# A change to a kernel

A Trainium2 kernel in raw Bass. Each change is traced through the code before it is run; then its result is given, and at the end why.

## The inputs

From the reference program:

~~~python
kernel_name = 'mk_flamingo_gated_d2_seqx_r8_d5ea69'
~~~

The reference program's inputs, by name, type and shape:

~~~text
x: float32 [64, 64, 128]
ctx_1024: float32 [64, 64, 128]
g_xattn: float32 [2]
g_ffn: float32 [2]
L0_xattn_wq_w: float32 [128, 1024]
L0_xattn_wq_b: float32 [1024]
L0_xattn_wk_w: float32 [128, 1024]
L0_xattn_wk_b: float32 [1024]
L0_xattn_wv_w: float32 [128, 1024]
L0_xattn_wv_b: float32 [1024]
L0_xattn_mk: float32 [1, 128, 1024]
L0_xattn_mv: float32 [1, 128, 1024]
L0_xattn_wo_w: float32 [1024, 128]
L0_xattn_wo_b: float32 [128]
L0_ffn_Wqkv: float32 [6, 128, 3072]
L0_ffn_q_scale: float32 [6, 64]
L0_ffn_k_scale: float32 [6, 64]
L0_ffn_Wo: float32 [6, 1024, 128]
L0_ffn_ln_g: float32 [6, 128]
L0_ffn_ln_b: float32 [6, 128]
L0_ffn_W1: float32 [6, 128, 682]
L0_ffn_b1: float32 [6, 682]
L0_ffn_W2: float32 [6, 341, 128]
L0_ffn_b2: float32 [6, 128]
L1_xattn_w_kv: float32 [128, 256]
L1_xattn_w_q: float32 [128, 128]
L1_xattn_w_la: float32 [128, 16]
L1_xattn_w_proj: float32 [128, 128]
L1_xattn_b_proj: float32 [128]
L1_xattn_att_weight: float32 [1]
L1_ffn_gate_w: float32 [8, 128]
L1_ffn_gate_bias: float32 [8]
L1_ffn_w1: float32 [8, 128, 128]
L1_ffn_w3: float32 [8, 128, 128]
L1_ffn_w2: float32 [8, 128, 128]
L1_ffn_sw1: float32 [256, 128]
L1_ffn_sw3: float32 [256, 128]
L1_ffn_sw2: float32 [128, 256]
~~~

## The kernel

This version passes the check below. Parts that the changes do not touch are left out, as marked.

~~~python
from contextlib import ExitStack
import concourse.bass as bass
from concourse import mybir
P = 128
B, S, D = 64, 64, 128
BT = P // S
NT = B // BT
H, DK = 16, 64
HP = H // 2
INNER = H * DK
MEM = 128
DEPTH = 6
WINDOW = 32
FI = int(D * 4 * 2 / 3)
FBLK = [(0, P), (P, P), (2 * P, FI - 2 * P)]
FT = 2
NF = NT // FT
L1H, L1D = 16, 8
NE = 8
NEX = NE + 2
MT = 4
NM = NT // MT
NB = 8
QK_SCALE = 8.0
START = 16
MASKED = -1e30
EPS = 1e-5
ALU = mybir.AluOpType
ACT = mybir.ActivationFunctionType
# ... lines 30 to 33 left out
AX = mybir.AxisListType.X
CONSTS = {}
# ... lines 36 to 40 left out
NCONST = _at
def build(nc, x, ctx, g_xattn, g_ffn, wq_w, wq_b, wk_w, wk_b, wv_w, wv_b, mk, mv, wo_w, wo_b,
# ... lines 43 to 45 left out
    with ExitStack() as stack:
        def sb(name, shape, dt=F32):
            return stack.enter_context(nc.sbuf_tensor(name, shape, dt))
        sems = {}
        def sem(name):
            if name not in sems:
                sems[name] = stack.enter_context(nc.semaphore(name))
            return sems[name]
        X = sb("X", [P, NT, D])
        Y = sb("Y", [P, NT, D])
        CT = sb("CT", [P, NT, D])
        K = sb("K", [P, NCONST])
        def const(name):
            a, n = CONSTS[name]
            return K[:, a:a + n]
# ... lines 61 to 101 left out
        G = sb("G", [P, NT, NE])
        xs = sb("xs", [P, 2, D])
        xcT = sb("xcT", [P, 2, P])
        big = sb("big", [P, 2, HP, 2, P])
        kT = sb("kT", [P, HP, P])
        V = sb("V", [P, 2, HP * DK])
# ... lines 108 to 116 left out
        pj = [stack.enter_context(nc.psum_tensor(f"pj{i}", [P, 512], F32)) for i in range(2)]
        pt_ = stack.enter_context(nc.psum_tensor("turn", [P, 512], F32))
        sc = stack.enter_context(nc.psum_tensor("sc", [P, 1024], F32))
        pp = stack.enter_context(nc.psum_tensor("pp", [P, 512], F32))
        po = [stack.enter_context(nc.psum_tensor(f"po{i}", [P, 512], F32)) for i in range(2)]
# ... lines 122 to 125 left out
        U = [[bq[:, 1024 + 512 * i:1536 + 512 * i] for i in range(4)], [qn[:, i, :] for i in range(4)]]
# ... lines 127 to 133 left out
        ssc = sb("ssc", [P, 32])
        xh = sb("xh", [P, 32])
        ny = sb("ny", [P, 2, 32])
        nw = sb("nw", [P, 32])
# ... lines 138 to 152 left out
        def bc(ap, n):
            return ap.unsqueeze(len(ap.shape)).broadcast_to(list(ap.shape) + [n])
        def pbc(ap, n=P):
            return ap.partition_broadcast(n)
        s_ld = sem("loaded")
        loads = [0]
        ATT_LOADS = 4 * 16
        FFN_LOADS = (1 + 1 + 1 + 1 + 2 + 3 * 2) * 16
# ... lines 161 to 165 left out
        def expert_T(k, ex):
            return eT[k][:, ex, :] if ex < NE else sT[:, (1, 3, 2).index(k), ex - NE, :]
        def expert_natural(k, ex):
            return (dict(zip((1, 3, 2), (wst1, wst3, wst2)))[k][:, ex, :] if ex < NE
                    else sst[:, (1, 3, 2).index(k), ex - NE, :])
        TURNS = [(k, ex) for k in (1, 3, 2) for ex in range(NEX)]
        TURN4 = [TURNS[i:i + 4] for i in range(0, len(TURNS), 4)]
        L1HALF = L1H // 2
        def by_head(v):
            return v.rearrange("p (j t) -> p j t", t=S)
        def h8(buf, i, h):
            return buf[:, i, L1HALF * h:L1HALF * h + L1HALF]
        l_e1 = [[e[:, 2 * i + h, :] for h in range(2)] for i in range(2)]
        l_e2 = [[qn[:, 2 * i + h, :] for h in range(2)] for i in range(2)]
        l_km = [bq[:, 1024 * i:1024 * i + 1024].rearrange("p (b j t) -> p b j t", b=BT, t=S) for i in range(2)]
# ... lines 181 to 188 left out
        l_o2, l_os, l_oT = oT[:, 4, :], oT[:, 5, :], oT[:, 6, :]
# ... lines 190 to 194 left out
        l_c1 = sb("l_c1", [P, 2, L1H])
        l_r2 = sb("l_r2", [P, L1H])[:, :]
        def l_heads(v):
            return v.rearrange("p (k a d) -> p k a d", a=2, d=L1D)
        def l_pairs(v):
            return v.rearrange("p (k a) -> p k a", a=2)
# ... lines 201 to 205 left out
        block = stack.enter_context(nc.Block())
        def past_waits(eng, name):
            eng.sem_inc(sem(name), 1)
        def reaches(eng, name, count):
            if not (isinstance(count, int) and count <= 0):
                eng.wait_ge(sem(name), count)
        def pipeline(eng, n, body, base=0, stages=2):
            def tile(k):
                return base + k, k
            for k in range(stages - 1):
                body(*(tile(k - s) if s <= k else None for s in range(stages)))
            rounds = (n - stages + 1) // 2
            with eng.Fori(0, rounds) as i:
                for k in range(stages - 1, stages + 1):
                    body(*((i * 2 + base + (k - s), i * 2 + (k - s)) for s in range(stages)))
            for k in range(stages - 1 + 2 * rounds, n + stages - 1):
                body(*(tile(k - s) if k - s < n else None for s in range(stages)))
        class Tile:
            def __init__(self, g, t, par, half):
                self.g, self.t, self.par, self.half = g, t, par, half
        def stream(eng, n, body, base, hbase, stages, slots=2):
            def tile(k):
                return Tile(base + k, k, k % slots, hbase + k // slots)
            for k in range(stages - 1):
                body(*(tile(k - s) if s <= k else None for s in range(stages)))
            rounds = (n - stages + 1) // slots
            with eng.Fori(0, rounds) as i:
                for k in range(stages - 1, stages - 1 + slots):
                    body(*(Tile(i * slots + base + (k - s), i * slots + (k - s), (k - s) % slots, i + hbase + (k - s) // slots)
                           for s in range(stages)))
            for k in range(stages - 1 + slots * rounds, n + stages - 1):
                body(*(tile(k - s) if k - s < n else None for s in range(stages)))
        def head_start(eng, *names):
            for name in names:
                eng.sem_inc(sem(name), START)
        def past(eng, name, count):
            eng.wait_ge(sem(name), count + START)
        @block.sync
        def _(sp):
            def load(dst, src):
                sp.dma_start(dst, src, allow_slow_non_contiguous=True).then_inc(s_ld, 16)
# ... lines 247 to 273 left out
            def attention_weights(l):
                if l:
                    past(sp, "d_wo", l * NT)
                sp.dma_start(wqkv[:, :], Wqkv[l, :, :]).then_inc(sem("att_loaded"), 16)
                sp.dma_start(wo[:, :, :], Wo[l, :, :].rearrange("(c p) n -> p c n", p=P)).then_inc(sem("att_loaded"), 16)
                sp.dma_start(qs[:, 0, :], pbc(q_scale[l, :])).then_inc(sem("att_loaded"), 16)
                sp.dma_start(qs[:, 1, :], pbc(k_scale[l, :])).then_inc(sem("att_loaded"), 16)
# ... lines 281 to 285 left out
                def fload(dst, src):
                    sp.dma_start(dst, src, allow_slow_non_contiguous=True).then_inc(sem("ffn_loaded"), 16)
# ... lines 288 to 296 left out
            def shifted(dst, src, name):
                sp.dma_start(dst[:, :, 0:64], src[:, :, 0:64]).then_inc(sem(name), 16)
                for bb in range(BT):
                    r = bb * S
                    sp.dma_start(dst[r + 1:r + S, :, 64:D], src[r:r + S - 1, :, 64:D]).then_inc(sem(name), 16)
            def attention_tile(g, t, par):
                sp.wait_ge(sem("y_ready"), g + 1)
                past_waits(sp, "went_on")
                past(sp, "d_xT", g - 1)
                past_waits(sp, "went_on")
                shifted(xsd[:, par:par + 1, :], Y[:, bass.ds(t, 1), :], "d_in%d" % par)
            def ffn_round(g, r, par):
                past(sp, "d_res", g * FT + FT)
                past_waits(sp, "went_on")
                past(sp, "f_xn", g - 1)
                past_waits(sp, "went_on")
                shifted(xsf[:, par, :, :], Y[:, bass.ds(r * FT, FT), :], "f_in%d" % par)
            def both_slots(first, n, body, base):
                with sp.Fori(0, (n - first) // 2) as i:
                    for par in range(2):
                        body(i * 2 + (base + first + par), i * 2 + (first + par), par)
            def x_tile(t, par):
                past(sp, "x_T", t - 1)
                past_waits(sp, "went_on")
                sp.dma_start(xsx[:, par, 0:1, :], Y[:, bass.ds(t, 1), :]).then_inc(sem("x_in%d" % par), 16)
                sp.dma_start(xsx[:, par, 1:2, :], CT[:, bass.ds(t, 1), :]).then_inc(sem("x_in%d" % par), 16)
# ... lines 323 to 344 left out
            def l_tile(t, par):
                past(sp, "l_T", t - 1)
                past_waits(sp, "went_on")
                sp.dma_start(xsx[:, par, 0:1, :], Y[:, bass.ds(t, 1), :]).then_inc(sem("l_in%d" % par), 16)
                sp.dma_start(xsx[:, par, 1:2, :], CT[:, bass.ds(t, 1), :]).then_inc(sem("l_in%d" % par), 16)
# ... lines 350 to 353 left out
            for m in range(NM):
                sp.wait_ge(sem("m_out"), m + 1)
                sp.dma_start(od[:, m * MT:m * MT + MT, :], X[:, m * MT:m * MT + MT, :]).then_inc(sem("stored"), 16)
            sp.wait_ge(sem("stored"), 16 * NM)
        NLOAD = 26 * 16
        @block.gpsimd
        def _(pool):
            def rsqrt_many(n):
                pool.wait_ge(sem("n_var"), n)
                nc.gpsimd.tensor_scalar(var[:, :], var[:, :], EPS, None, ALU.add).then_inc(sem("n_eps"), 1)
                pool.wait_ge(sem("n_eps"), n)
                nc.gpsimd.tensor_tensor(rstd[:, :], var[:, :], nhalf, ALU.pow).then_inc(sem("n_rstd"), 1)
            nc.gpsimd.memset(l_half[:, 0:2], 0.5)
            nc.gpsimd.memset(l_half[:, 2:4], 0.5 / S)
            nc.gpsimd.memset(l_la[:, :], 0.0).then_inc(sem("l_la0"), 1)
            head_start(pool, "l_ga", "l_os", "l_km", "l_xb", "l_z", "x_p", "d_un", "d_pr", "d_add", "d_nt", "f_eps", "f_rstd")
            nc.gpsimd.memset(xsd[:, :, :], 0.0)
            nc.gpsimd.memset(xsf[:, :, :, :], 0.0).then_inc(sem("edge"), 1)
            pool.wait_ge(sem("edge"), 1)
            nc.gpsimd.memset(hT[64:96, :, 2, :], 1.0).then_inc(sem("hT_one"), 1)
            pool.wait_ge(sem("hT_one"), 1)
            pool.wait_ge(s_ld, NLOAD)
            rsqrt_many(1)
            def x_body(n, a, b, c):
                def probs(tile, s):
                    for par in range(2):
                        k = s * 2 + par
                        past(pool, "x_r", tile.g * 8 + (k + 1))
                        ev = x_e[k].rearrange("p (a t) -> p a t", a=2)
                        nc.gpsimd.tensor_tensor(ev, ev, bc(x_rc[:, k, :], 192), ALU.mult).then_inc(sem("x_p"), 1)
                if c:
                    probs(c, 2)
                    probs(c, 3)
                if b:
                    probs(b, 0)
                    probs(b, 1)
            stream(pool, NT, x_body, 0, 0, 4)
            rsqrt_many(2)
            pool.wait_ge(sem("n_y"), 2)
            def d_body(n, a, b, c):
                def unit(i):
                    if b:
                        if i == 0:
                            past(pool, "d_nt", b.g * 4 + 4)
                        uv = U[b.par][i].rearrange("p (h d) -> p h d", d=DK)
                        nc.gpsimd.tensor_tensor(uv, uv, bc(ny[:, b.par, 8 * i:8 * i + 8], DK), ALU.mult).then_inc(sem("d_un"), 1)
                def probs(p):
                    if c:
                        past(pool, "d_rc", c.g * 2 + (p + 1))
                        ev = e[:, p, :].rearrange("p (a t) -> p a t", t=S)
                        nc.gpsimd.tensor_tensor(ev, ev, bc(rc[:, p, 0:8], S), ALU.mult).then_inc(sem("d_pr"), 1)
                def turn_sum(i):
                    if a:
                        past(pool, "d_r", a.g * 4 + (i + 1))
                        nc.gpsimd.tensor_tensor(U[a.par][i], U[a.par][i], t2b[i % 2], ALU.add).then_inc(sem("d_add"), 1)
                unit(0)
                unit(1)
                unit(2)
                probs(0)
                unit(3)
                probs(1)
                for i in range(4):
                    turn_sum(i)
                if a:
                    y, w = ny[:, a.par, :], nw[:, :]
                    past(pool, "d_rn", a.g + 1)
                    nc.gpsimd.tensor_tensor(w, y, y, ALU.mult).then_inc(sem("d_nt"), 1)
                    past(pool, "d_nt", a.g * 4 + 1)
                    nc.gpsimd.tensor_tensor(w, w, ssc[:, :], ALU.mult).then_inc(sem("d_nt"), 1)
                    past(pool, "d_nt", a.g * 4 + 2)
                    past_waits(pool, "went_on")
                    nc.gpsimd.tensor_scalar(w, w, -0.5, 1.5, ALU.mult, ALU.add).then_inc(sem("d_nt"), 1)
                    past(pool, "d_nt", a.g * 4 + 3)
                    past(pool, "d_add", a.g * 4 + 4)
                    nc.gpsimd.tensor_tensor(y, y, w, ALU.mult).then_inc(sem("d_nt"), 1)
            def f_body(a, b, c, d):
                if a:
                    past(pool, "f_mv", a.g + 1)
                    nc.gpsimd.tensor_tensor(m2[:, 0:FT], var[:, 0:FT], const("eps")[:, 0:FT], ALU.add).then_inc(sem("f_eps"), 1)
                    past(pool, "f_eps", a.g + 1)
                    past(pool, "f_xn", a.g)
                    nc.gpsimd.tensor_tensor(rstd[:, 0:FT], m2[:, 0:FT], nhalf[:, 0:FT], ALU.pow).then_inc(sem("f_rstd"), 1)
            with pool.Fori(0, DEPTH) as l:
                stream(pool, NT, d_body, l * NT, l * (NT // 2), 4)
                stream(pool, NF, f_body, l * NF, l * (NF // 2), 4)
            rsqrt_many(3)
            pool.wait_ge(sem("n_y"), 3)
            def l_body(a, b, c, d, e_):
                if b:
                    k = b.par % 2
                    past(pool, "l_gs", b.g + 1)
                    nc.gpsimd.tensor_tensor(l_gm[:, k, :], l_gm[:, k, :], l_half[:, :], ALU.mult).then_inc(sem("l_g1"), 1)
                    pool.wait_ge(sem("l_g1"), b.g * 2 + 1)
                    nc.gpsimd.tensor_tensor(l_gm[:, k, 0:2], l_gm[:, k, 0:2], l_gm[:, k, 2:4], ALU.add).then_inc(sem("l_g1"), 1)
                    pool.wait_ge(sem("l_g1"), b.g * 2 + 2)
                    past(pool, "l_gr", b.g - 1)
                    past_waits(pool, "went_on")
                    nc.gpsimd.tensor_copy(l_gb[k].rearrange("p (b s) -> p b s", b=BT), bc(l_gm[:, k, 0:2], S)).then_inc(sem("l_ga"), 1)
                if e_:
                    past(pool, "l_t2", e_.g + 1)
                    past(pool, "l_oT", e_.g)
                    nc.gpsimd.tensor_tensor(l_os, l_o1[e_.par % 2], l_o2, ALU.add).then_inc(sem("l_os"), 1)
                if a:
                    past(pool, "l_kq", a.g + 1)
                    past(pool, "l_s", a.g - 1)
                    kk = l_kq[a.par % 2][:, 0, :].rearrange("p (b t) -> p b t", b=BT)
                    for bb in range(BT):
                        nc.gpsimd.tensor_tensor(l_km[a.par % 2][:, bb], kk[:, bb, :].unsqueeze(1).broadcast_to([P, L1HALF, S]),
                                                bc(const("headmask"), S), ALU.mult).then_inc(sem("l_km"), 1)
                if b:
                    nc.gpsimd.tensor_tensor(X[:, b.t, :], X[:, b.t, :], lpb[:, :], ALU.add).then_inc(sem("l_xb"), 1)
                if c:
                    k = c.par % 2
                    past(pool, "l_c1", c.g + 1)
                    for h in range(2):
                        past(pool, "l_T2", c.g * 2 - 3 + h)
                        nc.gpsimd.tensor_tensor(by_head(l_e2[k][h]), by_head(l_e1[k][h]), bc(l_c1[:, k, L1HALF * h:L1HALF * h + L1HALF], S), ALU.mult).then_inc(sem("l_z"), 1)
            nc.gpsimd.memset(l_vall, 0.0).then_inc(sem("zeroed"), 1)
            for par in range(2):
                pool.wait_ge(sem("zeroed"), par + 1)
                nc.gpsimd.memset(l_ones[par * 64:par * 64 + 64, :, 16 + par:17 + par], 1.0).then_inc(sem("zeroed"), 1)
            pool.wait_ge(sem("zeroed"), 3)
            pool.wait_ge(sem("l_la1"), 1)
# ... lines 477 to 480 left out
        def _(act):
# ... lines 482 to 492 left out
                def exps(s, par):
                    if b:
                        k = s * 2 + par
                        past(act, "x_m", b.g * 8 + (k + 1))
                        past(act, "x_t", b.g * 8 + (k - 7))
                        for a2 in range(2):
                            h = slice(a2 * 192, a2 * 192 + 192)
                            last = nc.scalar.activation(x_e[k][:, h], x_sc[s % 2][par][:, h], ACT.Exp,
                                                        bias=x_nm[:, k, a2:a2 + 1], accum_out=x_sm[:, k, a2:a2 + 1])
                        last.then_inc(sem("x_e"), 1)
                def turned(tile, s):
                    if tile:
                        past(act, "x_t", tile.g * 8 + (2 * s + 1))
                        past(act, "x_pv", tile.g * 4 + (s - 1))
                        nc.scalar.copy(x_pT[(s % 2) * 2], pp[:, 0:384]).then_inc(sem("x_c0"), 1)
# ... lines 508 to 530 left out
            def d_body(n, a, b, c):
                def square(i):
                    if a:
                        past(act, "d_ch", a.g * 4 + (i + 1))
                        past(act, "d_ss", a.g * 4 + (i - 1))
                        nc.scalar.activation(sqb[i % 2], pj[i % 2][:, :], ACT.Square).then_inc(sem("d_sq"), 1)
                def turned(i):
                    if b:
                        past(act, "d_tt", b.g * 4 + (i + 1))
                        if i == 0:
                            past(act, "d_s", b.g)
                        dst = (qT if i < 2 else kT)[:, (i % 2) * 4:(i % 2) * 4 + 4, :]
                        nc.scalar.copy(dst.rearrange("p h t -> p (h t)"), pt_[:, :]).then_inc(sem("d_tc"), 1)
                def probsT(p):
                    if c:
                        past(act, "d_pt", c.g * 2 + (p + 1))
                        if p == 0:
                            past(act, "d_pv", c.g)
                        nc.scalar.copy(pT[:, p, :], pp[:, :]).then_inc(sem("d_pc"), 1)
                def outT(a2):
                    if c:
                        if a2 == 0:
                            past(act, "d_pv", c.g + 1)
                            past(act, "d_wo", c.g)
                        ov = oT[:, :, :].rearrange("p (q a) t -> p a q t", a=2)[:, a2]
                        nc.scalar.copy(ov, po[a2][:, :].rearrange("p (q t) -> p q t", t=P)).then_inc(sem("d_oc"), 1)
                def values(bb):
                    if a:
                        past(act, "d_vp", a.g * 2 + (bb + 1))
                        if bb == 0:
                            past(act, "d_pv", a.g - 1)
                        nc.scalar.copy(Vd[a.par][:, bb, :], pj[bb][:, :]).then_inc(sem("d_vc"), 1)
                def exps(p):
                    if b:
                        past(act, "d_sub", b.g * 2 + (p + 1))
                        nc.scalar.activation(e[:, p, :], e[:, p, :], ACT.Exp).then_inc(sem("d_e"), 1)
# ... lines 567 to 581 left out
                if a:
                    past(act, "d_cl", a.g + 1)
                    nc.scalar.activation(xh[:, :], ssc[:, :], ACT.Ln).then_inc(sem("d_ln"), 1)
                outT(1)
                if a:
                    past(act, "d_ln", a.g + 1)
                    past(act, "d_un", a.g * 4 - 4)
                    nc.scalar.activation(ny[:, a.par, :], xh[:, :], ACT.Exp, scale=-0.5).then_inc(sem("d_rn"), 1)
                values(0)
                exps(0)
                values(1)
                exps(1)
            def f_body(a, b, c, d):
                def gelu(j):
                    if c:
                        n = FBLK[j][1]
                        past(act, "f_h", c.g * 3 + (j + 1))
                        past(act, "f_hT", c.g * 3 + (j - 2))
                        nc.scalar.activation(e[0:n, j, 0:256], f_hid[j][0:n, 0:256], ACT.Gelu, bias=fb1[0:n, 1, j:j + 1]).then_inc(sem("f_gl"), 1)
                gelu(0)
                gelu(1)
                if b:
                    past(act, "f_xnT", b.g + 1)
                    past(act, "f_h", b.g * 3 - 3)
                    nc.scalar.activation(kT[:, 2 * b.par:2 * b.par + 2, :].rearrange("p a t -> p (a t)"), pp[:, 0:2 * P], ACT.Identity, scale=fg[:, 0:1], bias=fg[:, 1:2]).then_inc(sem("f_xT"), 1)
                gelu(2)
# ... lines 608 to 616 left out
            def l_body(a, b, c, d, e_):
                def exp1(tile, h):
                    if tile:
                        past(act, "l_sb1", tile.g * 2 + (h + 1))
                        v = l_e1[tile.par % 2][h]
                        nc.scalar.activation(v, v, ACT.Exp, scale=L1D ** -0.5).then_inc(sem("l_ex1"), 1)
                def exp2(h):
                    if d:
                        past(act, "l_sb2", d.g * 2 + (h + 1))
                        v = l_e2[d.par % 2][h]
                        nc.scalar.activation(v, v, ACT.Exp).then_inc(sem("l_ex2"), 1)
                def turned1(h):
                    if c:
                        past(act, "l_T1", c.g * 2 + (h + 1))
                        past(act, "l_P1", c.g)
                        nc.scalar.copy(l_pT[0][h], pp[:, :]).then_inc(sem("l_C1"), 1)
                def turned2(h):
                    if e_:
                        past(act, "l_T2", e_.g * 2 + (h + 1))
                        past(act, "l_P2", e_.g)
                        nc.scalar.copy(l_pT[1][h], pt_[:, :]).then_inc(sem("l_C2"), 1)
                turned2(0)
                turned2(1)
                if b:
                    past(act, "l_gs", b.g + 1)
                    past(act, "l_P2", b.g - 3)
                    past_waits(act, "went_on")
                    for par in range(2):
                        r = slice(par * 64, par * 64 + 64)
# ... lines 646 to 686 left out
        def _(dve):
            def normalise(n, combine):
# ... lines 689 to 696 left out
                nc.vector.tensor_tensor(mean[:, :], st[:, :, 1], st[:, :, 4], ALU.add)
                nc.vector.tensor_tensor(dif[:, :], st[:, :, 1], st[:, :, 4], ALU.subtract)
                nc.vector.tensor_tensor(m2[:, :], st[:, :, 2], st[:, :, 5], ALU.add).then_inc(sem("n_1"), 1)
                dve.wait_ge(sem("n_1"), n)
                nc.vector.tensor_scalar(mean[:, :], mean[:, :], 0.5, None, ALU.mult)
                nc.vector.scalar_tensor_tensor(dif[:, :], dif[:, :], 0.25, dif[:, :], ALU.mult, ALU.mult).then_inc(sem("n_2"), 1)
                dve.wait_ge(sem("n_2"), n)
                nc.vector.scalar_tensor_tensor(var[:, :], m2[:, :], 1.0 / D, dif[:, :], ALU.mult, ALU.add).then_inc(sem("n_var"), 1)
                dve.wait_ge(sem("n_rstd"), n)
                with dve.Fori(0, NT // NB) as t:
                    for j in range(NB):
                        k = t * NB + j
                        nc.vector.tensor_scalar(Y[:, k, :], X[:, k, :], mean[:, bass.ds(k, 1)], rstd[:, bass.ds(k, 1)], ALU.subtract, ALU.mult).then_inc(sem("y_ready" if n == 2 else "n_t"), 1)
                dve.wait_ge(sem("y_ready" if n == 2 else "n_t"), NT * (n if n == 1 else 1 if n == 2 else n - 1))
                nc.vector.tensor_copy(tmp[:, 0:1], mean[:, 0:1]).then_inc(sem("n_y"), 1)
            head_start(dve, "l_gs", "l_c1", "l_rc1", "l_t1", "l_t2", "l_mx1", "l_mx2", "l_sb1", "l_sb2", "l_res", "x_ev", "x_m", "x_r", "x_c1", "x_res", "d_r", "d_ss", "d_cl", "d_mx", "d_sub", "d_sm", "d_rc", "d_res",
                       "f_xn", "f_hT", "f_st", "f_ag", "f_mv")
            dve.wait_ge(s_ld, NLOAD)
            nc.vector.tensor_scalar(law[:, 1:2], law[:, 0:1], -1.0, 1.0, ALU.mult, ALU.add)
            dve.wait_ge(sem("tanh"), 1)
            nc.vector.tensor_scalar(xq[:, :], xq[:, :], DK ** -0.5, None, ALU.mult)
            nc.vector.tensor_scalar(qb[:, :], qb[:, :], DK ** -0.5, None, ALU.mult)
            normalise(1, False)
            def x_body(n, a, b, c):
                def plus_bias(what, i):
                    if a:
                        past(dve, "x_ch", a.g * 6 + (4 + i if what == "v" else 2 * i + "qk".index(what)) + 1)
                        hs = slice(4 * i, 4 * i + 4)
                        if what == "q":
                            if i == 0:
                                past(dve, "x_s", a.g * 4 - 4)
                            nc.vector.tensor_tensor(x_q[a.par][:, hs, :], pj[0][:, :].rearrange("p (h t) -> p h t", h=4), bc(qb[:, hs], P), ALU.add).then_inc(sem("x_ev"), 1)
                        elif what == "k":
                            nc.vector.tensor_tensor(x_k[a.par][:, hs, :], pj[0][:, :].rearrange("p (h t) -> p h t", h=4), bc(kb[:, hs], P), ALU.add).then_inc(sem("x_ev"), 1)
                        else:
                            if i == 0:
                                past(dve, "x_pv", a.g * 4 - 4)
                            nc.vector.tensor_tensor(x_v[a.par][:, i, :], pj[0][:, :], vb[:, :, :].rearrange("p q c -> p (q c)"), ALU.add).then_inc(sem("x_ev"), 1)
                def row_max(s, par):
                    if b:
                        past(dve, "x_s", b.g * 4 + (s + 1))
                        k = s * 2 + par
                        sv = x_sc[s % 2][par].rearrange("p (a t) -> p a t", a=2)
                        nc.vector.tensor_reduce(x_nm[:, k, :], sv, AX, ALU.max, negate=True).then_inc(sem("x_m"), 1)
                def invert(s, par):
                    if b:
                        k = s * 2 + par
                        past(dve, "x_e", b.g * 8 + (k + 1))
                        nc.vector.reciprocal(x_rc[:, k, :], x_sm[:, k, :]).then_inc(sem("x_r"), 1)
                def turned(tile, s):
                    if tile:
                        past(dve, "x_t", tile.g * 8 + (2 * s + 2))
                        past(dve, "x_pv", tile.g * 4 + (s - 1))
                        nc.vector.tensor_copy(x_pT[(s % 2) * 2 + 1], pp[:, 0:384]).then_inc(sem("x_c1"), 1)
                plus_bias("q", 0)
                row_max(0, 0)
# ... lines 753 to 778 left out
                if c:
                    dve.wait_ge(sem("x_tmp"), c.g + 1)
                    nc.vector.scalar_tensor_tensor(X[:, c.t, :], tmp[:, :], tg[:, 0:1], X[:, c.t, :], ALU.mult, ALU.add).then_inc(sem("x_res"), 1)
                invert(3, 1)
            stream(dve, NT, x_body, 0, 0, 4)
            past(dve, "x_res", NT)
            normalise(2, False)
            def d_body(n, a, b, c):
                def rope(i):
                    if a:
                        w = i // 2
                        past(dve, "d_sq", a.g * 4 + (i + 1))
                        past(dve, "d_tt", a.g * 4 + (i - 7))
                        past(dve, "d_add", a.g * 4 + (i - 1))
                        pv = pj[i % 2][:, :].rearrange("p (h d) -> p h d", d=DK)
                        t1v = U[a.par][i].rearrange("p (h d) -> p h d", d=DK)
                        t2v = t2b[i % 2].rearrange("p (h a d) -> p h a d", a=2, d=DK // 2)
                        swapped = pj[i % 2][:, :].rearrange("p (h a d) -> p h a d", a=2, d=DK // 2)[:, :, ::-1, :]
                        cos = rc_[:, w, :].unsqueeze(1).broadcast_to([P, 8, DK])
                        sin = rs_[:, w, :].rearrange("p (a d) -> p a d", a=2).unsqueeze(1).broadcast_to([P, 8, 2, DK // 2])
                        nc.vector.tensor_tensor(t1v, pv, cos, ALU.mult)
                        nc.vector.tensor_tensor(t2v, swapped, sin, ALU.mult).then_inc(sem("d_r"), 1)
                def square_sum(i):
                    if a:
                        past(dve, "d_sq", a.g * 4 + (i + 1))
                        nc.vector.tensor_reduce(ss[:, i, :], sqb[i % 2].rearrange("p (h d) -> p h d", d=DK), AX, ALU.add).then_inc(sem("d_ss"), 1)
                def clamp():
                    if a:
                        past(dve, "d_ss", a.g * 4 + 4)
                        past(dve, "d_nt", a.g * 4)
                        nc.vector.tensor_scalar(ssc[:, :], ss[:, :, :].rearrange("p c h -> p (c h)"), 1e-24, None, ALU.max).then_inc(sem("d_cl"), 1)
                def row_max(p):
                    if b:
                        past(dve, "d_s", b.g + 1)
                        sv = sc[:, p * 512:p * 512 + 512].rearrange("p (a t) -> p a t", t=S)
                        nc.vector.tensor_reduce(mx[:, p, 0:8], sv, AX, ALU.max).then_inc(sem("d_mx"), 1)
                def below_max(p):
                    if b:
                        past(dve, "d_mx", b.g * 2 + (p + 1))
                        past(dve, "d_pt", b.g * 2 + (p - 1))
                        sv = sc[:, p * 512:p * 512 + 512].rearrange("p (a t) -> p a t", t=S)
                        nc.vector.tensor_tensor(e[:, p, :].rearrange("p (a t) -> p a t", t=S), sv, bc(mx[:, p, 0:8], S), ALU.subtract).then_inc(sem("d_sub"), 1)
                def row_sum(p):
                    if b:
                        past(dve, "d_e", b.g * 2 + (p + 1))
                        nc.vector.tensor_reduce(sm[:, p, 0:8], e[:, p, :].rearrange("p (a t) -> p a t", t=S), AX, ALU.add).then_inc(sem("d_sm"), 1)
                def invert(p):
                    if b:
                        past(dve, "d_sm", b.g * 2 + (p + 1))
                        past(dve, "d_pr", b.g * 2 + (p - 1))
                        nc.vector.reciprocal(rc[:, p, 0:8], sm[:, p, 0:8]).then_inc(sem("d_rc"), 1)
                rope(0)
                square_sum(0)
                rope(1)
                square_sum(1)
                square_sum(2)
                rope(2)
                square_sum(3)
                clamp()
                rope(3)
                row_max(0)
                row_max(1)
                below_max(0)
                below_max(1)
                row_sum(0)
                row_sum(1)
                invert(0)
                invert(1)
                if c:
                    past(dve, "d_wo", c.g + 1)
                    nc.vector.tensor_tensor(Y[:, c.t, :], pp[:, 0:D], Y[:, c.t, :], ALU.add).then_inc(sem("d_res"), 1)
            def f_body(a, b, c, d):
                if b:
                    past(dve, "f_rstd", b.g + 1)
                    past(dve, "f_xnT", b.g)
                    for i in range(FT):
                        last = nc.vector.tensor_scalar(fxn[:, 128 * i:128 * i + 128], xsf[:, b.par, i, :], dif[:, 2 * i:2 * i + 1], rstd[:, i:i + 1], ALU.subtract, ALU.mult)
                    last.then_inc(sem("f_xn"), 1)
                def gated(j):
                    if c:
                        n = FBLK[j][1]
                        past(dve, "f_gl", c.g * 3 + (j + 1))
                        if j == 0:
                            past(dve, "f_y", c.g - 1)
                        nc.vector.scalar_tensor_tensor(hT[0:n, c.par, j, :], f_hid[j][0:n, 256:512], fb1[0:n, 0, j:j + 1], e[0:n, j, 0:256], ALU.add, ALU.mult).then_inc(sem("f_hT"), 1)
                if a:
                    dve.wait_ge(sem("f_in%d" % a.par), a.half * 48 + 48)
                    for i in range(FT):
                        last = nc.vector.bn_stats(st[:, i, :], xsf[:, a.par, i, :])
                    last.then_inc(sem("f_st"), 1)
                gated(0)
                gated(1)
                if a:
                    past(dve, "f_st", a.g + 1)
                    past(dve, "f_xn", a.g)
                    past_waits(dve, "went_on")
                    for i in range(FT):
                        last = nc.vector.bn_aggr(dif[:, 2 * i:2 * i + 2], st[:, i, :])
                    last.then_inc(sem("f_ag"), 1)
                if d:
                    past(dve, "f_y", d.g + 1)
                    ds = bass.ds(d.t * FT, FT)
                    nc.vector.tensor_tensor(Y[:, ds, :], sc[:, d.par * 512:d.par * 512 + 2 * D].rearrange("p (a d) -> p a d", a=2), Y[:, ds, :], ALU.add).then_inc(sem("y_ready"), FT)
                if a:
                    past(dve, "f_ag", a.g + 1)
                    past(dve, "f_eps", a.g)
                    nc.vector.tensor_copy(var[:, 0:FT], dif[:, 1:2 * FT:2]).then_inc(sem("f_mv"), 1)
                gated(2)
            with dve.Fori(0, DEPTH) as l:
                dve.wait_ge(sem("att_loaded"), l * ATT_LOADS + ATT_LOADS)
                past(dve, "d_r", l * (NT * 4))
                for w, (cn, sn) in enumerate((("qcos", "qsin"), ("kcos", "ksin"))):
                    temper = 1.0 if w else QK_SCALE
                    nc.vector.scalar_tensor_tensor(rc_[:, w, :], const(cn), temper, qs[:, w, :], ALU.mult, ALU.mult)
                    nc.vector.scalar_tensor_tensor(rs_[:, w, 0:32], const(sn)[:, 0:32], temper, qs[:, w, 32:64], ALU.mult, ALU.mult)
                    last = nc.vector.scalar_tensor_tensor(rs_[:, w, 32:64], const(sn)[:, 32:64], temper, qs[:, w, 0:32], ALU.mult, ALU.mult)
                last.then_inc(sem("tables"), 1)
                dve.wait_ge(sem("tables"), l + 1)
                stream(dve, NT, d_body, l * NT, l * (NT // 2), 4)
                dve.wait_ge(sem("ffn_loaded"), l * FFN_LOADS + FFN_LOADS)
                stream(dve, NF, f_body, l * NF, l * (NF // 2), 4)
            dve.wait_ge(sem("y_ready"), NT * (DEPTH + 1))
            normalise(3, True)
            def l_body(a, b, c, d, e_):
                def max1(h):
                    if b:
                        past(dve, "l_s", b.g + 1)
                        nc.vector.tensor_reduce(h8(mx, 0, h), by_head(sc[:, h * 512:h * 512 + 512]), AX, ALU.max).then_inc(sem("l_mx1"), 1)
                def sub1(h):
                    if b:
                        past(dve, "l_mx1", b.g * 2 + (h + 1))
                        past(dve, "l_z", b.g * 2 - 3 + h)
                        nc.vector.tensor_tensor(by_head(l_e1[b.par % 2][h]), by_head(sc[:, h * 512:h * 512 + 512]), bc(h8(mx, 0, h), S), ALU.subtract).then_inc(sem("l_sb1"), 1)
                def max2(h):
                    if d:
                        past(dve, "l_z", d.g * 2 + (h + 1))
                        nc.vector.tensor_reduce(h8(mx, 1, h), by_head(l_e2[d.par % 2][h]), AX, ALU.max).then_inc(sem("l_mx2"), 1)
                def sub2(h):
                    if d:
                        past(dve, "l_mx2", d.g * 2 + (h + 1))
                        v = by_head(l_e2[d.par % 2][h])
                        nc.vector.tensor_tensor(v, v, bc(h8(mx, 1, h), S), ALU.subtract).then_inc(sem("l_sb2"), 1)
                def weighted(tile, k, rw, dst, done):
                    nc.vector.tensor_tensor(l_heads(dst), l_out[k][:, :, 0:16].rearrange("p k (a d) -> p k a d", a=2),
                                            bc(l_pairs(rw), L1D), ALU.mult).then_inc(sem(done), 1)
# ... lines 924 to 944 left out
                if e_:
                    past(dve, "l_pr", e_.g + 1)
                    past(dve, "l_xb", e_.g + 1)
                    past_waits(dve, "went_on")
                    nc.vector.tensor_tensor(X[:, e_.t, :], pj[1][:, 0:D], X[:, e_.t, :], ALU.add).then_inc(sem("l_res"), 1)
                if c:
                    k = c.par % 2
                    past(dve, "l_P1", c.g + 1)
                    nc.vector.reciprocal(l_pairs(l_rc[:, k, :]), l_out[0][:, :, 16:18]).then_inc(sem("l_rc1"), 1)
                if a:
                    past(dve, "l_kq", a.g + 1)
                    past(dve, "l_ga", a.g - 1)
                    gv = pj[0][:, 2 * P:3 * P].rearrange("p (b t) -> p b t", b=BT)
                    nc.vector.tensor_reduce(l_gm[:, a.par % 2, 0:2], gv, AX, ALU.max)
                    nc.vector.tensor_reduce(l_gm[:, a.par % 2, 2:4], gv, AX, ALU.add).then_inc(sem("l_gs"), 1)
                if c:
                    past(dve, "l_rc1", c.g * 2 + 1)
                    past(dve, "l_gr", c.g + 1)
                    past(dve, "l_z", c.g * 2 - 2)
                    nc.vector.tensor_tensor(l_c1[:, k, :], pj[1][:, 0:L1H], l_rc[:, k, :], ALU.mult).then_inc(sem("l_c1"), 1)
                    nc.vector.tensor_scalar(l_rw[:, k, :], l_rc[:, k, :], law[:, 1:2], None, ALU.mult).then_inc(sem("l_rc1"), 1)
                sub1(1)
            dve.wait_ge(sem("l_la0"), 1)
# ... lines 968 to 977 left out
            def stepped(ins):
                step[0] += 1
                ins.then_inc(sem("r_st"), 1)
            def follows():
                dve.wait_ge(sem("r_st"), step[0])
            def per_tile(v):
                return bc(v[:, :], NE)
            def per_expert(v):
                return v.unsqueeze(1).broadcast_to([P, NT, NE])
# ... lines 987 to 1021 left out
            with dve.Fori(0, NM) as m:
                def hidden(ex):
                    dve.wait_ge(sem("m_silu"), m * NEX + (ex + 1))
                    dve.wait_ge(sem("m_y"), m * NEX + max(ex - 1, 0))
                    nc.vector.tensor_tensor(pT[:, ex % 2, :], h_banks[ex % 2][1][:, :], e[:, ex % 2, :], ALU.mult).then_inc(sem("m_hT"), 1)
                hidden(0)
                for ex in range(NEX):
# ... lines 1029 to 1040 left out
                    dve.wait_ge(sem("m_acc"), m * NEX + ex)
                    nc.vector.tensor_tensor(acc, av if ex < NE else yv, acc, ALU.add).then_inc(sem("m_acc"), 1)
                dve.wait_ge(sem("m_acc"), m * NEX + NEX)
                Xm = X[:, bass.ds(m * MT, MT), :]
                nc.vector.scalar_tensor_tensor(Xm, acc, tg[:, 3:4], Xm, ALU.mult, ALU.add).then_inc(sem("m_out"), 1)
        @block.tensor
        def _(pe):
# ... lines 1048 to 1057 left out
            def x_body(n, a, b, c):
                def scores(s):
                    if b:
                        past(pe, "x_ev", b.g * 6 + (2 * (s // 2) + 2))
                        past(pe, "x_e", b.g * 8 + (2 * s - 2))
                        past_waits(pe, "went_on")
                        for a2 in range(2):
                            for par in range(2):
# ... lines 1066 to 1079 left out
                        past(pe, "x_p", tile.g * 8 + (k + 1))
# ... lines 1081 to 1083 left out
                            past(pe, "x_c1", tile.g * 4 + s)
# ... lines 1085 to 1089 left out
                def pv(tile, s):
                    if tile:
                        past(pe, "x_c0", tile.g * 4 + (s + 1))
                        past(pe, "x_c1", tile.g * 4 + (s + 1))
                        if s == 0:
                            past(pe, "x_ev", tile.g * 6 + 6)
                            past(pe, "x_oc", tile.g * 2)
                        past_waits(pe, "went_on")
                        c0 = s * P
                        for a2 in range(2):
# ... lines 1100 to 1172 left out
            def d_body(n, a, b, c):
                def chunk(i):
                    if a:
                        if i == 0:
                            past(pe, "d_xc", a.g + 1)
                        if i < 2:
                            past(pe, "d_vc", a.g * 2 + (i - 1))
                        else:
                            past(pe, "d_r", a.g * 4 + (i - 1))
                        mm(pj[i % 2][:, :], xcT[:, a.par, :], wqkv[:, i * 512:i * 512 + 512], start=True, stop=True).then_inc(sem("d_ch"), 1)
                def values(bb):
                    if a:
                        past(pe, "d_r", a.g * 4 + (bb + 3))
                        wv = wqkv[:, 2 * INNER:3 * INNER].rearrange("p (q a c) -> p a q c", a=2, c=2 * DK)
                        for a2 in range(2):
                            last = mm(pj[bb][a2 * 64:a2 * 64 + 64, :].rearrange("p (q c) -> p q c", c=2 * DK), xcT[:, a.par, bb * 64:bb * 64 + 64], wv[:, a2], start=True, stop=True)
                        last.then_inc(sem("d_vp"), 1)
                def turn(i):
                    if b:
                        past(pe, "d_un", b.g * 4 + (i + 1))
                        if i == 2 and n:
                            past(pe, "d_xc", n.g + 1)
                        else:
                            past(pe, "d_tc", b.g * 4 + i)
                        for j in range(4):
                            last = nc.tensor.transpose(pt_[:, j * P:j * P + P], U[b.par][i][:, j * P:j * P + P], ident)
                        last.then_inc(sem("d_tt"), 1)
# ... lines 1200 to 1214 left out
                def probsT(p):
                    if c:
                        past(pe, "d_pr", c.g * 2 + (p + 1))
                        if p:
                            past(pe, "d_pc", c.g * 2 + 1)
                        else:
                            past(pe, "d_res", c.g)
                        for q in range(4):
                            last = nc.tensor.transpose(pp[:, q * P:q * P + P], e[:, p, q * P:q * P + P], ident)
                        last.then_inc(sem("d_pt"), 1)
                def pv():
                    if c:
                        past(pe, "d_pc", c.g * 2 + 2)
                        past(pe, "d_oc", c.g * 2)
                        past_waits(pe, "went_on")
                        for q in range(4):
                            for a2 in range(2):
# ... lines 1232 to 1265 left out
            def f_body(a, b, c, d):
                def hidden(j):
                    if c:
                        o, n = FBLK[j]
                        if j == 0:
                            past(pe, "f_xT", c.g + 1)
                        past(pe, "f_hT", c.g * 3 + (j - 2))
                        for k in (1, 0):
                            last = mm(f_hid[j][0:n, (1 - k) * 256:(1 - k) * 256 + 256], fw1[:, k * FI + o:k * FI + o + n], kT[:, 2 * c.par:2 * c.par + 2, :].rearrange("p a t -> p (a t)"), start=True, stop=True)
                        last.then_inc(sem("f_h"), 1)
                hidden(0)
                hidden(1)
                if d:
                    past(pe, "f_hT", d.g * 3 + 3)
                    pe.wait_ge(sem("y_ready"), d.g * FT + (NT - 2))
                    s0 = d.par * 512
                    for i in range(FT):
                        for j, (o, n) in enumerate(FBLK):
                            k = n + (j == 2)
                            last = mm(sc[:, s0 + i * D:s0 + i * D + D], hT[0:k, d.par, j, i * P:i * P + P], fw2[0:k, j, :], start=(j == 0), stop=(j == 2))
                    last.then_inc(sem("f_y"), 1)
                if b:
                    past(pe, "f_xn", b.g + 1)
                    past(pe, "f_xT", b.g)
                    for i in range(FT):
                        last = nc.tensor.transpose(pp[:, i * P:i * P + P], fxn[:, i * P:i * P + P], ident)
                    last.then_inc(sem("f_xnT"), 1)
                hidden(2)
# ... lines 1294 to 1302 left out
            def l_body(a, b, c, d, e_):
                def turn(tile, k, h):
                    if tile:
                        past(pe, "l_ex%d" % (k + 1), tile.g * 2 + (h + 1))
                        past(pe, "l_C%d" % (k + 1), tile.g * 2 + h)
                        src = (l_e1, l_e2)[k][tile.par % 2][h]
                        for j in range(4):
                            last = nc.tensor.transpose((pp, pt_)[k][:, j * P:j * P + P], src[:, j * P:j * P + P], ident)
                        last.then_inc(sem("l_T%d" % (k + 1)), 1)
                def pv(tile, k):
                    if tile:
                        past(pe, "l_C%d" % (k + 1), tile.g * 2 + 2)
                        past(pe, "l_t%d" % (k + 1), tile.g)
                        past_waits(pe, "went_on")
                        for p in range(8):
                            for bb in range(BT):
                                q = slice(bb * 64, bb * 64 + 64)
                                last = mm(l_out[k][q, p, :], l_pT[k][p // 4][:, (p % 4) * P + bb * 64:(p % 4) * P + bb * 64 + 64],
                                          l_vp[tile.par][:, bb, p, :], start=True, stop=True)
                        last.then_inc(sem("l_P%d" % (k + 1)), 1)
# ... lines 1323 to 1395 left out
            def r_routed(i):
                pe.wait_ge(sem("r_c%d" % (i % 2)), i // 2 + 1)
                for t in range(4 * i, 4 * i + 4):
                    last = mm(r_logits[:, t, :], CT[:, t, :], egT[:, :], start=True, stop=True)
                return last
# ... lines 1401 to 1410 left out
                def up(ex):
                    pe.wait_ge(sem("m_hT"), m * NEX + max(ex - 1, 0))
                    rows = CT[:, bass.ds(m * MT, MT), :].rearrange("p a t -> p (a t)")
                    mm(h_banks[ex % 2][0][:, :], expert_T(1, ex), rows, start=True, stop=True)
                    mm(h_banks[ex % 2][1][:, :], expert_T(3, ex), rows, start=True, stop=True).then_inc(sem("m_h"), 1)
                def down(ex):
                    pe.wait_ge(sem("m_hT"), m * NEX + (ex + 1))
                    pe.wait_ge(sem("m_acc"), m * NEX + (ex - 1 if ex >= 2 else 0))
                    for j in range(MT):
                        last = mm(sc[:, (ex % 2) * 512 + j * P:(ex % 2) * 512 + j * P + P], pT[:, ex % 2, j * P:j * P + P], expert_T(2, ex), start=True, stop=True)
                    last.then_inc(sem("m_y"), 1)
# ... lines 1422 to 1426 left out
_INS = ['x', 'ctx_1024', 'g_xattn', 'g_ffn', 'L0_xattn_wq_w', 'L0_xattn_wq_b', 'L0_xattn_wk_w', 'L0_xattn_wk_b',
# ... lines 1428 to 1432 left out
def shape_constants():
# ... lines 1434 to 1436 left out
    def put(name, a):
        o, n = CONSTS[name]
        k[:, o:o + n] = a
# ... lines 1440 to 1453 left out
    for name, sc in (("q", scale), ("k", f(1.0) / scale)):
        put(name + "cos", np.tile(np.cos(freqs) * sc, (BT, 1)))
        put(name + "sin", np.tile(np.sin(freqs) * sc * sign, (BT, 1)))
    i, j = np.arange(S)[:, None], np.arange(S)[None, :]
    put("band", np.tile(np.where((i < j) | (i > j + WINDOW), f(MASKED), f(0)), (BT, 1)))
# ... lines 1459 to 1465 left out
def kernel(**inputs):
# ... lines 1467 to 1471 left out
    for name in _INS + ["consts"]:
        a = shape_constants() if name == "consts" else np.ascontiguousarray(inputs[name])
        arrays[f"in_{name}"] = a
        args.append(nc.dram_tensor(f"in_{name}", a.shape, mybir.dt.from_np(a.dtype), kind="ExternalInput").ap())
    args.append(nc.dram_tensor("out_x", (B, S, D), F32, kind="ExternalOutput").ap())
# ... lines 1477 to 1480 left out
~~~

## The check

Each version is built for the chip and then run in the instruction-level simulator with its race detector on. The run must end, and the outputs must be finite and agree with the reference within bounds. A version can fail by a data race, a semaphore race, a deadlock, NaN or inf, wrong values, a read of memory that it has not written, or a refusal by the build. The simulator fills memory that was never written with NaN and refuses most reads of bytes that still belong to an earlier tile.

## Change 1, to the kernel above

~~~diff
--- before.py
+++ after.py
@@ -366,7 +366,7 @@
             nc.gpsimd.memset(l_half[:, 0:2], 0.5)
             nc.gpsimd.memset(l_half[:, 2:4], 0.5 / S)
             nc.gpsimd.memset(l_la[:, :], 0.0).then_inc(sem("l_la0"), 1)
-            head_start(pool, "l_ga", "l_os", "l_km", "l_xb", "l_z", "x_p", "d_un", "d_pr", "d_add", "d_nt", "f_eps", "f_rstd")
+            head_start(pool, "l_ga", "l_os", "l_km", "l_xb", "l_z", "x_p", "d_un", "d_pr", "d_add", "f_eps", "f_rstd")
             nc.gpsimd.memset(xsd[:, :, :], 0.0)
             nc.gpsimd.memset(xsf[:, :, :, :], 0.0).then_inc(sem("edge"), 1)
             pool.wait_ge(sem("edge"), 1)
@@ -394,7 +394,7 @@
                 def unit(i):
                     if b:
                         if i == 0:
-                            past(pool, "d_nt", b.g * 4 + 4)
+                            past(pool, "d_nt", b.g * 3 + 3)
                         uv = U[b.par][i].rearrange("p (h d) -> p h d", d=DK)
                         nc.gpsimd.tensor_tensor(uv, uv, bc(ny[:, b.par, 8 * i:8 * i + 8], DK), ALU.mult).then_inc(sem("d_un"), 1)
                 def probs(p):
@@ -414,18 +414,6 @@
                 probs(1)
                 for i in range(4):
                     turn_sum(i)
-                if a:
-                    y, w = ny[:, a.par, :], nw[:, :]
-                    past(pool, "d_rn", a.g + 1)
-                    nc.gpsimd.tensor_tensor(w, y, y, ALU.mult).then_inc(sem("d_nt"), 1)
-                    past(pool, "d_nt", a.g * 4 + 1)
-                    nc.gpsimd.tensor_tensor(w, w, ssc[:, :], ALU.mult).then_inc(sem("d_nt"), 1)
-                    past(pool, "d_nt", a.g * 4 + 2)
-                    past_waits(pool, "went_on")
-                    nc.gpsimd.tensor_scalar(w, w, -0.5, 1.5, ALU.mult, ALU.add).then_inc(sem("d_nt"), 1)
-                    past(pool, "d_nt", a.g * 4 + 3)
-                    past(pool, "d_add", a.g * 4 + 4)
-                    nc.gpsimd.tensor_tensor(y, y, w, ALU.mult).then_inc(sem("d_nt"), 1)
             def f_body(a, b, c, d):
                 if a:
                     past(pool, "f_mv", a.g + 1)
@@ -709,7 +697,7 @@
                         nc.vector.tensor_scalar(Y[:, k, :], X[:, k, :], mean[:, bass.ds(k, 1)], rstd[:, bass.ds(k, 1)], ALU.subtract, ALU.mult).then_inc(sem("y_ready" if n == 2 else "n_t"), 1)
                 dve.wait_ge(sem("y_ready" if n == 2 else "n_t"), NT * (n if n == 1 else 1 if n == 2 else n - 1))
                 nc.vector.tensor_copy(tmp[:, 0:1], mean[:, 0:1]).then_inc(sem("n_y"), 1)
-            head_start(dve, "l_gs", "l_c1", "l_rc1", "l_t1", "l_t2", "l_mx1", "l_mx2", "l_sb1", "l_sb2", "l_res", "x_ev", "x_m", "x_r", "x_c1", "x_res", "d_r", "d_ss", "d_cl", "d_mx", "d_sub", "d_sm", "d_rc", "d_res",
+            head_start(dve, "l_gs", "l_c1", "l_rc1", "l_t1", "l_t2", "l_mx1", "l_mx2", "l_sb1", "l_sb2", "l_res", "x_ev", "x_m", "x_r", "x_c1", "x_res", "d_r", "d_ss", "d_cl", "d_nt", "d_mx", "d_sub", "d_sm", "d_rc", "d_res",
                        "f_xn", "f_hT", "f_st", "f_ag", "f_mv")
             dve.wait_ge(s_ld, NLOAD)
             nc.vector.tensor_scalar(law[:, 1:2], law[:, 0:1], -1.0, 1.0, ALU.mult, ALU.add)
@@ -805,7 +793,6 @@
                 def clamp():
                     if a:
                         past(dve, "d_ss", a.g * 4 + 4)
-                        past(dve, "d_nt", a.g * 4)
                         nc.vector.tensor_scalar(ssc[:, :], ss[:, :, :].rearrange("p c h -> p (c h)"), 1e-24, None, ALU.max).then_inc(sem("d_cl"), 1)
                 def row_max(p):
                     if b:
@@ -827,6 +814,15 @@
                         past(dve, "d_sm", b.g * 2 + (p + 1))
                         past(dve, "d_pr", b.g * 2 + (p - 1))
                         nc.vector.reciprocal(rc[:, p, 0:8], sm[:, p, 0:8]).then_inc(sem("d_rc"), 1)
+                def polish():
+                    if a:
+                        y, w = ny[:, a.par, :], nw[:, :]
+                        past(dve, "d_rn", a.g + 1)
+                        nc.vector.tensor_tensor(w, y, ssc[:, :], ALU.mult).then_inc(sem("d_nt"), 1)
+                        past(dve, "d_nt", a.g * 3 + 1)
+                        nc.vector.tensor_tensor(w, w, y, ALU.mult).then_inc(sem("d_nt"), 1)
+                        past(dve, "d_nt", a.g * 3 + 2)
+                        nc.vector.scalar_tensor_tensor(y, w, 3.0, y, ALU.subtract, ALU.mult).then_inc(sem("d_nt"), 1)
                 rope(0)
                 square_sum(0)
                 rope(1)
@@ -837,6 +833,7 @@
                 clamp()
                 rope(3)
                 row_max(0)
+                polish()
                 row_max(1)
                 below_max(0)
                 below_max(1)
@@ -888,7 +885,7 @@
                 dve.wait_ge(sem("att_loaded"), l * ATT_LOADS + ATT_LOADS)
                 past(dve, "d_r", l * (NT * 4))
                 for w, (cn, sn) in enumerate((("qcos", "qsin"), ("kcos", "ksin"))):
-                    temper = 1.0 if w else QK_SCALE
+                    temper = -0.5 if w else -0.5 * QK_SCALE
                     nc.vector.scalar_tensor_tensor(rc_[:, w, :], const(cn), temper, qs[:, w, :], ALU.mult, ALU.mult)
                     nc.vector.scalar_tensor_tensor(rs_[:, w, 0:32], const(sn)[:, 0:32], temper, qs[:, w, 32:64], ALU.mult, ALU.mult)
                     last = nc.vector.scalar_tensor_tensor(rs_[:, w, 32:64], const(sn)[:, 32:64], temper, qs[:, w, 0:32], ALU.mult, ALU.mult)
~~~

### Trace

1. The hunks, in order.
 - Pool's `head_start` drops "d_nt".
 - Pool `unit(0)` waits d_nt at `b.g * 3 + 3` instead of `b.g * 4 + 4`.
 - Pool's five-instruction-long refinement block on `ny` and `nw` is removed, four arithmetic instructions with waits on d_rn, d_nt and d_add.
 - The Vector `head_start` gains "d_nt".
 - `clamp` loses its wait on d_nt.
 - `polish()` is added on Vector: three instructions on `nw`, `ny` and `ssc`, each incrementing d_nt.
 - `polish()` is called between `row_max(0)` and `row_max(1)`.
 - `temper` becomes -0.5 or -0.5 * QK_SCALE, touching `rc_` and `rs_`.
 Correction to the third item: the block has four arithmetic instructions, not five.

2. The arithmetic. The old block computed y·(1.5 − 0.5·ssc·y²). The new one computes w = y·ssc, w = w·y, then `scalar_tensor_tensor(y, w, 3.0, y, ALU.subtract, ALU.mult)`, which is (w − 3)·y = −2·y·(1.5 − 0.5·w). Is the −2 cancelled? Both cos and sin tables carry −0.5 now, for q and for k. `rope` multiplies them into U and `unit` multiplies by `ny`, so −0.5 · −2 = 1. The norm comes from `sqb`, the square of `pj`, which does not see the tables. Values agree to rounding.

3. Counts of d_nt. Vector adds START = 16 once, then 3 per tile. Tile 0 makes 19, tile 15 makes 64, and tile 191, the last of 6 × 32, makes 592. `unit(0)` for g = 0, 15 and 191 waits 3 + 16, 48 + 16 and 576 + 16: the same numbers. Inside `polish`, g*3+1 and g*3+2 are met only by its own first and second increments. All increments come from Vector in one order, so no two producers compete on the printed lines.

4. Can `polish` close a cycle? It waits d_rn for tile a. ACT raises d_rn after Ln (needs d_cl, from `clamp`, earlier in the same Vector body), after `outT(1)` for tile c, and after d_un at a.g*4 − 4. `outT` needs d_pv, which needs d_pc, d_pt and d_pr; pool's `probs` needs d_rc of tile c, raised in the preceding Vector body. Pool's `unit` before it needs d_nt of tile b, also the preceding body. PE `probsT(0)` needs d_res at c.g, again earlier. Nothing printed between these needs `row_max(1)` or a later Vector instruction of this body. Parts of the ACT body and of the PE body are left out; the printed chain has no cycle.

5. Does `clamp` without its d_nt wait overwrite `ssc` too early? Readers of tile g are ACT's Ln and `polish`'s first instruction. Vector passed d_rn for g, which follows d_ln, so Ln is complete. Vector also waited g*3+1, raised by the reader in `polish`. Both come before the next `clamp` in Vector order. Closed by `past(dve, "d_rn", a.g + 1)` and `past(dve, "d_nt", a.g * 3 + 1)`.

6. Is `nw` rewritten for tile g+1 while the third instruction of tile g still reads it? In the body where a is g+1, `row_max(0)` waits d_s for b = g. The printed chain to it goes through `turned`, `turn` (d_un of tile g) and `unit(0)` (d_nt at g*3+3), with the score lines left out. ACT's own `turned` calls for tile g also stand around `outT`, in lines partly left out. That reuse rests on the scores of tile g needing its turned q and k, which is their data.

7. `ny`. ACT writes slot a.par after d_un at 4·(g − 1), so all four units of tile g − 2, the previous user of the slot, are done; those waited for its `polish`. Vector rewrites the slot after d_rn and pool reads after d_nt 3g+3. No gap. The operands are SBUF fp32 and legal for Vector.

8. What went with the removed block besides its arithmetic? It held `past(pool, "d_add", a.g * 4 + 4)` before the last multiply, and that multiply raised the d_nt that `unit(0)` later waited for. So U was covered: `turn_sum(i)` writes `U[a.par][i]` on pool with `.then_inc(sem("d_add"), 1)`, and the next body's `unit(i)` reads and rewrites the same `U[b.par][i]` on pool. Does the new d_nt carry the same fact?

9. Tile 0 by hand. Pool body 0 issues `turn_sum(0)` to `turn_sum(3)`, which raise d_add to 17, 18, 19 and 20. Vector's `rope(i)` waits d_add at i − 1, so `rope(3)` waits 2 + 16 = 18: sums 0 and 1 are complete. `polish` follows with d_rn, whose chain is d_ln, d_cl, d_ss, d_sq and d_un: no d_add. So d_nt = 19 proves sums 0 and 1 only. `turn_sum(3)` waits d_r 4, raised by `rope(3)` itself, just before `polish`, so sum 3 may well be in flight when d_nt arrives.

10. Pool body 1 issues `unit(0)` after d_nt 19, then `unit(1)`, `unit(2)` and, after `probs(0)`, `unit(3)`. `unit(0)` and `unit(1)` are covered by step 9. `unit(2)` reads U[0][2], last written by `turn_sum(2)`, and no printed wait on pool reaches d_add 19 before it. For `unit(3)`, `probs(0)` has c absent here; in a middle body it waits d_rc of tile c, raised by `invert(0)` in the preceding Vector body, which again holds only d_add +2 of tile b. The same gap recurs at tiles 15 and 191.

11. Does pool order close it alone? The Trainium skill, on the GPSIMD engine, says completion does not hold back the next Pool instruction: a core starts N+1 once its own share of N is finished. Its stale-read warning concerns partitions another core wrote, and here each core rereads its own 16, so the silicon hazard is narrower. The check, however, looks for accesses that nothing orders, and the kernel takes a completion wait for its dependent pool pairs: `n_eps` in `rsqrt_many`, `l_g1` on `l_gm`, `f_eps` on `m2`, and the removed d_add wait, whose purpose was exactly U. With that edge gone, `turn_sum(2)` and `unit(2)` are a write and a read-write with no semaphore between them.

12. Weighing. Arithmetic, counts, `ssc`, `nw` and `ny` hold on the printed lines, and no deadlock shows. The open item is U slots 2 and 3 between `turn_sum` and `unit`, missing an ordering edge on every tile from the first. The forecast is a data race, with the residual chance that same-engine, same-partition pool order is accepted.

Verdict before the run: it fails with a data race (chance of passing: 14 in 100).

### Result

The version failed with a data race.

~~~text
RaceCondition: Single-core race (core 0)
READ(big) without proper synchronization with prior op WRITE(big) which is Pool instruction #274, but this READ is only synchronized with Pool instructions through #273.
Prior Instruction I-1570 :  PL TensorTensor wait:S[d_r]>=R[Pool_tmp_1567] out=[dt.float32@big_set+2048:[[4096, 128], [1, 512]]] in=[dt.float32@big_set+2048:[[4096, 128], [1, 512]], dt.float32@big_set+3072:[[4096, 128], [1, 512]]] op=AluOpType.add  update:S[d_add]++1
Current Instruction I-1582 :  PL TensorTensor out=[dt.float32@big_set+2048:[[4096, 128], [1, 512]]] in=[dt.float32@big_set+2048:[[4096, 128], [1, 512]], dt.float32@ny_set+16:[[64, 128], [1, 8], [0, 64]]] op=AluOpType.mult  update:S[d_un]++1
~~~

## Trying a fix

Steps 8 to 11 found this: I-1570 is `turn_sum(2)` writing `big` at 2048, I-1582 is `unit(2)` rereading it, ordered only through Pool #273. A repair can wait for all four `d_add` increments of tile b; `unit(0)` precedes every unit, so one wait there suffices.

~~~diff
--- before.py
+++ after.py
@@ -396,4 +396,5 @@
                         if i == 0:
                             past(pool, "d_nt", b.g * 3 + 3)
+                            past(pool, "d_add", b.g * 4 + 4)
                         uv = U[b.par][i].rearrange("p (h d) -> p h d", d=DK)
                         nc.gpsimd.tensor_tensor(uv, uv, bc(ny[:, b.par, 8 * i:8 * i + 8], DK), ALU.mult).then_inc(sem("d_un"), 1)
~~~

Before `unit(0)` of tile b, the preceding Pool body has issued exactly 4 * b.g + 4 sums, so the wait is met without later work and covers slots 0 to 3. The next sums follow that wait in Pool order, so no uncounted increment races it. `polish` and the moved `d_nt` increments stay. The remaining risk is a second race or wrong value hidden by this fault, perhaps through left-out lines. Chance of passing: 87 in 100.

The patched version passed the check.

The run confirms that one wait before `unit(0)` cures the race that the check reports; the patched version was not run on a chip. It also holds `unit(0)` and `unit(1)` for sums 2 and 3, giving up that overlap, as the kernel before the change did; waits at each unit would be narrower. "exactly 4 * b.g + 4 sums" is the total since tile 0; the preceding Pool body issues four.

## Why change 1 failed

Deciding rule, which the message bears out: the check takes a Pool read as ordered after an earlier Pool write of the same bytes only through a wait that reaches the write's completion or an explicit drain, not by queue order. Before the change, the last refinement multiply stood behind the `d_add` wait, and its `d_nt` increment carried that fact to `unit(0)`. For the chip, the Trainium skill's page on the GPSIMD engine warns of partitions that a different core wrote; here both operands start at partition 0, so each core rereads its own. Harm there is unclear.

The trace in hindsight. The forecast was right, and by the true cause; steps 8 to 10 decided it. Step 1's "five-instruction-long" is false: the removed block holds four arithmetic instructions, as the step itself corrects. Steps 9 and 10 misnumber the Pool bodies: `stream` first calls the body with only n present, so, counted from 0, tile 0's sums are in body 1 and its units in body 2; nothing rests on the numbers. The pass of the patched version settles, for the simulator, the doubts left in steps 2 to 7: the −2 against −0.5 scaling, the d_nt counts, and the reuse of `ssc`, `nw` and `ny`. Steps 4 and 6 rested partly on left-out lines. The residual chance in step 12, that Pool order might be accepted, is settled by the message.

To carry over. When a block moves from Pool to another engine, list each wait inside it and ask which later accesses relied on it, on Pool by standing behind it in the queue, or on any engine through an increment that the block made after it.
